# A change to a kernel

A Trainium2 kernel in Tile for eight cores. Each change is traced through the code before it is run; then its result is given, and at the end why.

## The inputs

From the reference program:

~~~python
kernel_name = 'mk_conv_preact_d1_conv_nchw256_269d1e'
_drawn_inputs = setup_float32
def setup_float32(seed: int = 0):
    np.random.seed(seed)
    _w = jnp.asarray
    def _rec_inputs():
        import jax
        import jax.numpy as jnp
        _gk = jax.random.key(0)
        x = -0.0003957 + 1 * jax.random.normal(jax.random.fold_in(_gk, 1), (16, 256, 56, 56), jnp.float32)
        return x
    x = _rec_inputs()
    def _L0_conv_setup():
        import jax, jax.numpy as jnp
        import numpy as np
        from jax import lax
        key = jax.random.key(0)
        k1, k2, k3 = jax.random.split(key, 3)
        N, Cin, H, W = (16, 256, 56, 56)
        K, Cout, ks = (4, 256, 3)
        x = jax.random.normal(k1, (N, Cin, H, W), dtype=jnp.float32)
        weight = jax.random.normal(k2, (K, Cout, Cin, ks, ks), dtype=jnp.float32)
        att_w = jax.random.normal(k3, (K, Cin), dtype=jnp.float32) * 0.02
        att_b = jnp.zeros((K,), dtype=jnp.float32)
        return {'x': x, 'weight': weight, 'att_w': att_w, 'att_b': att_b}
    _L0_conv_all = _L0_conv_setup()
    _L0_conv_in = {k: v for k, v in _L0_conv_all.items() if k in ('weight', 'att_w', 'att_b', )}
    del _L0_conv_all
    return {
        "x": x,
        "L0_conv_weight": _L0_conv_in["weight"],
        "L0_conv_att_w": _L0_conv_in["att_w"],
        "L0_conv_att_b": _L0_conv_in["att_b"],
    }
def setup_float32(seed=0):
    import zlib
    import numpy as np
    out = dict(_drawn_inputs(seed))
    spreads = {'L0_conv_att_b': (0.0, 0.319)}
    factors = {'L0_conv_att_w': 21.764}
    for name, (base, spread) in spreads.items():
        noise = np.random.default_rng([zlib.crc32(name.encode()), seed]).standard_normal(out[name].shape)
        drawn = base * np.exp(spread * noise) if base else spread * noise
        out[name] = jnp.asarray(drawn.astype(out[name].dtype))
    for name, factor in factors.items():
        out[name] = (out[name] * factor).astype(out[name].dtype)
    return out
def setup_inputs():
    return {k: jnp.asarray(v).astype(jnp.bfloat16) for k, v in setup_float32(0).items()}
~~~

## The kernel

This version passes the check below.

~~~python
import concourse.bass as bass
from concourse import mybir
from concourse.libnrt import PhysicalAddress, logical_to_physical_core_id, get_dma_mask_from_physical
BF = mybir.dt.bfloat16
F32 = mybir.dt.float32
ADD = mybir.AluOpType.add
SUB = mybir.AluOpType.subtract
MUL = mybir.AluOpType.mult
ACTF = mybir.ActivationFunctionType
POOL = mybir.EngineType.Pool
SP = mybir.EngineType.SP
PE = mybir.EngineType.PE
ACT = mybir.EngineType.Activation
DVE = mybir.EngineType.DVE
P = 128
NI = 2
HW = 56
MAXRP = 7
PITCH = 60
BLOCKS = [[7, 7, 7, 7], [7, 7, 7, 4, 3]]
RING = 5
NV = 3
EPS = 1e-5
def input_shard_spec():
    return {"x": (("core_a", "core_b", "hbm"), None, None, None)}
def kernel(tc, ins, outs):
    nc = tc.nc
    out = outs[0]
    x_d, w_d, aw_d, ab_d = ins["x"], ins["L0_conv_weight"], ins["L0_conv_att_w"], ins["L0_conv_att_b"]
    blocks = []
    for i in range(NI):
        r = 0
        for n in BLOCKS[i]:
            blocks.append((i, r, n))
            r += n
    steps = [(bi, c) for bi in range(len(blocks)) for c in range(2)]
    nsteps = len(steps)
    with (
        tc.sbuf_pool(name="const", bufs=1) as cp,
        tc.sbuf_pool(name="work", bufs=2) as wp,
        tc.psum_pool(name="ps", bufs=4) as pp,
    ):
        X = [cp.tile([P, 2, HW * HW], BF, name=f"x{i}") for i in range(NI)]
        W = [[cp.tile([P, 4, 128 * 9], BF, name=f"w{c}{h}") for h in range(2)] for c in range(2)]
        V = [cp.tile([P, 2, 4, MAXRP, PITCH], BF, name=f"v{i}") for i in range(NV)]
        U = [cp.tile([P, 2, 3, 2, 4, 128], BF, name=f"u{i}") for i in range(NI)]
        D = [cp.tile([P, 4, 128], BF, name=f"d{i}") for i in range(NI)]
        LAND = [cp.tile([P, 7, 2 * MAXRP * HW], BF, name=f"land{i}") for i in range(RING)]
        n2 = HW * HW // 2
        def load_x(i):
            for q in range(2):
                for h in (1, 0):
                    nc.sync.dma_start(
                        out=X[i][:, h, q * n2:(q + 1) * n2],
                        in_=x_d[i, h * 128:(h + 1) * 128, q * 28:(q + 1) * 28, :].rearrange("c h w -> c (h w)"),
                    )
        def load_w(c):
            for h in range(2):
                for k in range(4):
                    nc.sync.dma_start(
                        out=W[c][h][:, k, :],
                        in_=w_d[k, c * 128:(c + 1) * 128, h * 128:(h + 1) * 128, :, :].rearrange("o i a b -> o (i a b)"),
                    )
        with tc.manual_schedule(engines={SP}):
            load_x(0)
            load_w(0)
            load_w(1)
            load_x(1)
        aw = cp.tile([4, 256], BF, name="aw")
        nc.gpsimd.dma_start(out=aw[:], in_=aw_d[:, :])
        ab = cp.tile([1, 4], BF, name="ab")
        nc.gpsimd.dma_start(out=ab[:], in_=ab_d[:].rearrange("(o k) -> o k", o=1))
        ones = cp.tile([P, P], F32, name="ones")
        nc.vector.memset(ones[:], 1.0)
        dummy = cp.tile([P, 1], F32, name="dummy")
        nc.scalar.activation(out=dummy[:], in_=ones[:, 0:1], func=ACTF.Sigmoid)
        ident = cp.tile([P, P], BF, name="ident")
        nc.gpsimd.memset(ident[:], 0.0)
        nc.gpsimd.affine_select(out=ident[:], in_=ident[:], pattern=[[-1, P]], compare_op=mybir.AluOpType.not_equal,
                                fill=1.0, base=0, channel_multiplier=1)
        gmat = cp.tile([P, P], F32, name="gmat")
        nc.gpsimd.memset(gmat[:], 0.125)
        g3 = gmat[:].rearrange("p (g e) -> p g e", e=8)
        nc.gpsimd.affine_select(out=g3, in_=g3, pattern=[[-8, 16], [0, 8]], compare_op=mybir.AluOpType.is_ge,
                                fill=0.0, base=0, channel_multiplier=1)
        nc.gpsimd.affine_select(out=g3, in_=g3, pattern=[[8, 16], [0, 8]], compare_op=mybir.AluOpType.is_ge,
                                fill=0.0, base=7, channel_multiplier=-1)
        mhalf = cp.tile([P, 2], F32, name="mhalf")
        nc.gpsimd.memset(mhalf[:], -0.5)
        for v in V:
            v4 = v[:].rearrange("p h v r w -> p (h v r) w")
            nc.gpsimd.memset(v4[:, :, 0:2], 0.0)
            nc.gpsimd.memset(v4[:, :, 58:60], 0.0)
        awT = cp.tile([P, 2, 4], F32, name="awT")
        abf = cp.tile([1, 4], F32, name="abf")
        def att_consts():
            pst = pp.tile([P, 2, 512], F32, tag="ps", name="pst")
            for h in range(2):
                nc.tensor.matmul(pst[:, 0, h * 4:(h + 1) * 4], lhsT=aw[:, h * 128:(h + 1) * 128], rhs=ident[0:4, 0:4],
                                 start=True, stop=True)
            nc.vector.tensor_copy(out=awT[:].rearrange("p h k -> p (h k)"), in_=pst[:, 0, 0:8])
            nc.vector.tensor_copy(out=abf[:], in_=ab[:])
        S = {}
        def stat_tiles(i):
            S[i] = dict(
                st6=cp.tile([P, 2, 7, 6], F32, name=f"st6_{i}"), mv=cp.tile([P, 2, 2], F32, name=f"mv{i}"),
                me=cp.tile([P, 2, 2], F32, name=f"me{i}"), g=cp.tile([P, 2, 2], F32, name=f"g{i}"),
                var=cp.tile([P, 2], F32, name=f"var{i}"), sc=cp.tile([P, 2], F32, name=f"sc{i}"),
                bi=cp.tile([P, 2], F32, name=f"bi{i}"), pd=cp.tile([P, 2], F32, name=f"pd{i}"),
                pob=cp.tile([P, 2, P], F32, name=f"pob{i}"), att=cp.tile([P, 4], F32, name=f"att{i}"),
            )
        def stat(i, h, q):
            nc.vector.bn_stats(out=S[i]["st6"][:, h, q, :], in_=X[i][:, h, q * 448:(q + 1) * 448])
        def stat_end(i, h):
            t = S[i]
            mv, me = t["mv"], t["me"]
            nc.vector.bn_aggr(out=mv[:, h, :], in_=t["st6"][:, h, :, :].rearrange("p a b -> p (a b)"))
            nc.vector.tensor_copy(out=me[:, 0, h:h + 1], in_=mv[:, h, 0:1])
            nc.vector.scalar_tensor_tensor(out=me[:, 1, h:h + 1], in0=mv[:, h, 0:1], scalar=mv[:, h, 0:1], in1=mv[:, h, 1:2],
                                           op0=MUL, op1=ADD)
        def stat_act(i, h):
            acc = cp.tile([P, 2, 2], F32, name=f"acc{i}{h}")
            for q in range(2):
                junk = wp.tile([P, n2], BF, name="junk", bufs=1)
                nc.scalar.activation(out=junk[:], in_=X[i][:, h, q * n2:(q + 1) * n2], func=ACTF.Copy, scale=1.0 / (HW * HW),
                                     accum_out=acc[:, 0, q:q + 1])
                junk = wp.tile([P, n2], BF, name="junk", bufs=1)
                nc.scalar.activation(out=junk[:], in_=X[i][:, h, q * n2:(q + 1) * n2], func=ACTF.Square, scale=1.0 / HW,
                                     accum_out=acc[:, 1, q:q + 1])
            nc.vector.tensor_tensor(out=S[i]["me"][:, :, h], in0=acc[:, :, 0], in1=acc[:, :, 1], op=ADD)
        def norm_a(i):
            t = S[i]
            me, g, var = t["me"], t["g"], t["var"]
            psg = pp.tile([P, 2, 512], F32, tag="ps", name="psg")
            nc.tensor.matmul(psg[:, 0, 0:4], lhsT=gmat[:], rhs=me[:].rearrange("p a b -> p (a b)"), start=True, stop=True)
            nc.vector.tensor_copy(out=g[:].rearrange("p a b -> p (a b)"), in_=psg[:, 0, 0:4])
            nc.vector.tensor_tensor(out=var[:], in0=g[:, 0, :], in1=g[:, 0, :], op=MUL)
            nc.vector.tensor_tensor(out=var[:], in0=g[:, 1, :], in1=var[:], op=SUB)
            nc.vector.tensor_scalar(out=var[:], in0=var[:], scalar1=0.0, scalar2=EPS, op0=mybir.AluOpType.max, op1=ADD)
            nc.gpsimd.tensor_tensor(out=t["sc"][:], in0=var[:], in1=mhalf[:], op=mybir.AluOpType.pow)
            nc.vector.tensor_tensor(out=t["pd"][:], in0=me[:, 0, :], in1=g[:, 0, :], op=SUB)
        def norm_b(i):
            t = S[i]
            sc = t["sc"]
            for h in range(2):
                nc.vector.tensor_scalar(out=t["pob"][:, h, :], in0=ones[:], scalar1=t["pd"][:, h:h + 1], scalar2=sc[:, h:h + 1],
                                        op0=MUL, op1=MUL)
            nc.vector.scalar_tensor_tensor(out=t["bi"][:], in0=t["g"][:, 0, :], scalar=-1.0, in1=sc[:], op0=MUL, op1=MUL)
            psa = pp.tile([P, 2, 512], F32, tag="ps", name="psa")
            nc.tensor.matmul(psa[:, 0, 0:4], lhsT=ones[0:1, :], rhs=abf[:], start=True, stop=False)
            for h in range(2):
                nc.tensor.matmul(psa[:, 0, 0:4], lhsT=t["pob"][:, h, :], rhs=awT[:, h, :], start=False, stop=(h == 1))
            nc.scalar.activation(out=t["att"][:], in_=psa[:, 0, 0:4], func=ACTF.Sigmoid)
        def norm_c(i):
            for k in range(4):
                nc.vector.tensor_scalar(out=D[i][:, k, :], in0=ident[:], scalar1=S[i]["att"][:, k:k + 1], scalar2=0.5,
                                        op0=MUL, op1=MUL)
        def agg(i, c, kw):
            ps = pp.tile([P, 2, 512], F32, tag="ps", name="psw")
            for h in range(2):
                wv = W[c][h][:].rearrange("p k (i t) -> p k i t", t=9)
                for kh in range(3):
                    for k in range(4):
                        nc.tensor.matmul(ps[:, h, kh * 128:(kh + 1) * 128], lhsT=wv[:, k, :, kh * 3 + kw], rhs=D[i][:, k, :],
                                         start=(k == 0), stop=(k == 3))
            c0 = wp.tile([P, 2, 128], F32, name="c0")
            nc.scalar.copy(out=c0[:], in_=ps[:, :, 0:128])
            pg = ps[:, :, 0:384].rearrange("p h (g o) -> p h g o", g=3)
            for h in range(2):
                nc.scalar.mul(out=U[i][:, h, kw, c, 0:4:3, :], in_=pg[:, h, 0:3:2, :], mul=2.0)
            s = wp.tile([P, 2, 128], F32, name="s")
            nc.vector.tensor_tensor(out=s[:], in0=c0[:], in1=ps[:, :, 256:384], op=ADD)
            nc.vector.tensor_tensor(out=U[i][:, :, kw, c, 1, :], in0=s[:], in1=ps[:, :, 128:256], op=ADD)
            nc.vector.tensor_tensor(out=U[i][:, :, kw, c, 2, :], in0=s[:], in1=ps[:, :, 128:256], op=SUB)
        def xform(bi):
            i, rp0, n = blocks[bi]
            v = V[bi % NV]
            xn = wp.tile([P, 2, 2 * MAXRP + 2, HW], BF, name="xn")
            lo = 1 if rp0 == 0 else 0
            hi = 2 * n + 1 if 2 * (rp0 + n) == HW else 2 * n + 2
            if lo:
                nc.vector.memset(xn[:, :, 0, :], 0.0)
            if hi < 2 * n + 2:
                nc.vector.memset(xn[:, :, hi, :], 0.0)
            a = (2 * rp0 - 1 + lo) * HW
            for h in range(2):
                nc.vector.tensor_scalar(out=xn[:, h, lo:hi, :].rearrange("p r w -> p (r w)"),
                                        in0=X[i][:, h, a:a + (hi - lo) * HW],
                                        scalar1=S[i]["sc"][:, h:h + 1], scalar2=S[i]["bi"][:, h:h + 1], op0=MUL, op1=ADD)
            def d(j):
                return xn[:, :, j:j + 2 * n - 1:2, :]
            def o(j):
                return v[:, :, j, 0:n, 2:58]
            nc.vector.tensor_tensor(out=o(1), in0=d(1), in1=d(2), op=ADD)
            nc.vector.tensor_tensor(out=o(2), in0=d(2), in1=d(1), op=SUB)
            nc.vector.tensor_tensor(out=o(0), in0=d(0), in1=d(2), op=SUB)
            nc.vector.tensor_tensor(out=o(3), in0=d(3), in1=d(1), op=SUB)
        def conv(bi, c):
            i, rp0, rp = blocks[bi]
            v = V[bi % NV]
            n = rp * HW
            psb = pp.tile([P, 2, 512], F32, tag="ps", name="psb")
            psa = pp.tile([P, 2, 512], F32, tag="ps", name="psa2")
            for ps, slot, j in ((psb, 0, 1), (psb, 1, 2), (psa, 0, 0), (psa, 1, 3)):
                for q, (kw, h) in enumerate((kw, h) for kw in range(3) for h in range(2)):
                    nc.tensor.matmul(ps[:, slot, 0:n], lhsT=U[i][:, h, kw, c, j, :], rhs=v[:, h, j, 0:rp, 1 + kw:57 + kw],
                                     start=(q == 0), stop=(q == 5))
            m = MAXRP * HW
            a12 = wp.tile([P, 2, m], BF, name="a12")
            nc.scalar.copy(out=a12[:, :, 0:n], in_=psb[:, :, 0:n])
            a03 = wp.tile([P, 2, m], BF, name="a03")
            nc.scalar.copy(out=a03[:, :, 0:n], in_=psa[:, :, 0:n])
            tu = wp.tile([P, 2, m], BF, name="tu")
            nc.vector.tensor_tensor(out=tu[:, 0, 0:n], in0=a12[:, 0, 0:n], in1=a12[:, 1, 0:n], op=ADD)
            nc.vector.tensor_tensor(out=tu[:, 1, 0:n], in0=a12[:, 0, 0:n], in1=a12[:, 1, 0:n], op=SUB)
            r = wp.tile([P, 2, m], BF, name="r")
            nc.vector.tensor_tensor(out=r[:, :, 0:n], in0=tu[:, :, 0:n], in1=a03[:, :, 0:n], op=ADD)
            y = wp.tile([P, MAXRP, 2, HW], BF, name="y", bufs=4)
            yv = y[:, 0:rp].rearrange("p r e w -> p e r w")
            xv = X[i][:, c, 2 * rp0 * HW:2 * (rp0 + rp) * HW].rearrange("p (r e w) -> p e r w", r=rp, e=2)
            rv = r[:, :, 0:n].rearrange("p e (r w) -> p e r w", r=rp)
            nc.vector.tensor_tensor(out=yv, in0=rv, in1=xv, op=ADD)
            return y
        last_store = {}
        def ship(cc, s, y):
            bi, c = steps[s]
            i, rp0, rp = blocks[bi]
            e = 2 * rp * HW
            buf = LAND[s % RING][:, :, 0:e]
            ysrc = y[:, 0:rp].rearrange("p r e w -> p (r e w)")
            for arm in tc.SwitchCoreId([POOL, SP], n=128):
                rank = arm.logical % 8
                base = arm.logical - rank
                phys = [logical_to_physical_core_id(base + r, arm.node_id_4) for r in range(8)]
                if rank == 0:
                    if s >= RING:
                        for r in range(1, 8):
                            pa = PhysicalAddress.from_phys(phys[r], node_id=arm.node_id_4)
                            m = get_dma_mask_from_physical(phys[0], phys[r])
                            cc.remote_sem_update(cc.sems[nsteps + s], pid=pa.pnc, routing_id=pa.rid,
                                                 dma_engine_mask=m & -m, release=[LAND[s % RING][:]])
                    n = sum(bin(get_dma_mask_from_physical(phys[r], phys[0])).count("1") for r in range(1, 8))
                    cc.wait_inc(cc.sems[s], n, acquire=[buf])
                    o = out[:, c * 128:(c + 1) * 128, 2 * rp0:2 * (rp0 + rp), :].rearrange("n c h w -> c n (h w)")
                    nc.sync.dma_start(out=o[:, i, :], in_=ysrc)
                    nc.sync.dma_start(out=o[:, 2 + i:16:2, :], in_=buf)
                else:
                    pa = PhysicalAddress.from_phys(phys[0], node_id=arm.node_id_4)
                    m = get_dma_mask_from_physical(phys[rank], phys[0])
                    if s >= RING:
                        cc.wait_inc(cc.sems[nsteps + s], 1, acquire_for_writing=[LAND[s % RING][:]], block_collective=True)
                    cc.remote_dma(buf[:, rank - 1, :], ysrc, remote_sem=cc.sems[s],
                                  pid=pa.pnc, routing_id=pa.rid, dma_engine_mask=m)
        with (
            tc.collective(replica_groups=[list(range(8))], shared_outs=[t[:] for t in LAND], sems=2 * nsteps) as cc,
            tc.manual_schedule(engines={PE, ACT, DVE}),
        ):
            stat_tiles(0)
            stat_tiles(1)
            for q in range(7):
                stat(0, 0, q)
            stat_end(0, 0)
            stat_act(0, 1)
            att_consts()
            norm_a(0)
            norm_b(0)
            norm_c(0)
            xform(0)
            for kw in range(3):
                agg(0, 0, kw)
            s = 0
            y = conv(0, 0)
            ship(cc, 0, y)
            for kw in range(3):
                agg(0, 1, kw)
            xform(1)
            for s in range(1, nsteps):
                bi, c = steps[s]
                y = conv(bi, c)
                ship(cc, s, y)
                if c == 0 and bi + 1 < len(blocks):
                    if bi + 1 == 4 or bi > 0:
                        xform(bi + 1)
                if 1 <= s < 5:
                    for q in range(4 * (s - 1), min(14, 4 * s)):
                        stat(1, q // 7, q % 7)
                    if s == 4:
                        stat_end(1, 0)
                        stat_end(1, 1)
                if s == 5:
                    norm_a(1)
                    norm_b(1)
                    norm_c(1)
                if s in (5, 6, 7):
                    if s == 5:
                        agg(1, 0, 0)
                    if s == 6:
                        agg(1, 0, 1)
                        agg(1, 0, 2)
                    if s == 7:
                        for kw in range(3):
                            agg(1, 1, kw)
~~~

## The check

Each version is built for the chip and then run in the instruction-level simulator with its race detector on. The run must end, and the outputs must be finite and agree with the reference within bounds. A version can fail by a data race, a semaphore race, a deadlock, NaN or inf, wrong values, a read of memory that it has not written, or a refusal by the build. The simulator fills memory that was never written with NaN and refuses most reads of bytes that still belong to an earlier tile. Tile gives a tile its slot at its first write; tiles of one tag take their slots in the order in which the code first writes them, while other ready work may be reordered; a deadlock over slots is found when the kernel is built.

## Change 1, to the kernel above

~~~diff
--- before.py
+++ after.py
@@ -1,4 +1,4 @@
-import concourse.bass as bass
+from contextlib import ExitStack
 from concourse import mybir
 from concourse.libnrt import PhysicalAddress, logical_to_physical_core_id, get_dma_mask_from_physical
 BF = mybir.dt.bfloat16
@@ -18,7 +18,7 @@
 MAXRP = 7
 PITCH = 60
 BLOCKS = [[7, 7, 7, 7], [7, 7, 7, 4, 3]]
-RING = 5
+NL = 6
 NV = 3
 EPS = 1e-5
 def input_shard_spec():
@@ -39,28 +39,42 @@
         tc.sbuf_pool(name="const", bufs=1) as cp,
         tc.sbuf_pool(name="work", bufs=2) as wp,
         tc.psum_pool(name="ps", bufs=4) as pp,
+        ExitStack() as es,
     ):
         X = [cp.tile([P, 2, HW * HW], BF, name=f"x{i}") for i in range(NI)]
-        W = [[cp.tile([P, 4, 128 * 9], BF, name=f"w{c}{h}") for h in range(2)] for c in range(2)]
+        W = [cp.tile([P, 2, 4, 128 * 9], BF, name=f"w{c}") for c in range(2)]
         V = [cp.tile([P, 2, 4, MAXRP, PITCH], BF, name=f"v{i}") for i in range(NV)]
         U = [cp.tile([P, 2, 3, 2, 4, 128], BF, name=f"u{i}") for i in range(NI)]
         D = [cp.tile([P, 4, 128], BF, name=f"d{i}") for i in range(NI)]
-        LAND = [cp.tile([P, 7, 2 * MAXRP * HW], BF, name=f"land{i}") for i in range(RING)]
-        n2 = HW * HW // 2
+        LAND = [cp.tile([P, 7, 2 * MAXRP * HW], BF, name=f"land{i}") for i in range(NL)]
+        def landing(t, pattern):
+            return t[:].rearrange(pattern)[:, 0:7 * 2 * MAXRP * HW].rearrange("p (r e) -> p r e", r=7)
+        own = [t[:] for t in LAND]
+        freed = [landing(X[0], "p h e -> p (h e)"), landing(U[0], "p h k c j o -> p (h k c j o)"),
+                 landing(W[0], "p h k e -> p (h k e)"), landing(W[1], "p h k e -> p (h k e)")]
+        slots = own + own[0:2] + freed + own[2:6] + own[0:2]
+        grants = {6: (own[0:1], 2), 7: (own[1:2], 3), 8: (freed[0:2], 7), 10: (freed[2:4], 9), 12: (own[2:6], 9),
+                  16: (own[0:2], 10)}
+        gsem = {st: nsteps + j for j, st in enumerate(grants)}
+        lsem = nsteps + len(grants)
+        NQ = 4
+        nq = HW * HW // NQ
         def load_x(i):
-            for q in range(2):
-                for h in (1, 0):
+            for q in range(NQ):
+                for h in ((0, 1) if q < 3 else (1, 0)):
                     nc.sync.dma_start(
-                        out=X[i][:, h, q * n2:(q + 1) * n2],
-                        in_=x_d[i, h * 128:(h + 1) * 128, q * 28:(q + 1) * 28, :].rearrange("c h w -> c (h w)"),
+                        out=X[i][:, h, q * nq:(q + 1) * nq],
+                        in_=x_d[i, h * 128:(h + 1) * 128, q * 14:(q + 1) * 14, :].rearrange("c h w -> c (h w)"),
                     )
         def load_w(c):
             for h in range(2):
                 for k in range(4):
                     nc.sync.dma_start(
-                        out=W[c][h][:, k, :],
+                        out=W[c][:, h, k, :],
                         in_=w_d[k, c * 128:(c + 1) * 128, h * 128:(h + 1) * 128, :, :].rearrange("o i a b -> o (i a b)"),
                     )
+        cc = es.enter_context(tc.collective(replica_groups=[list(range(8))], shared_outs=[t[:] for t in (*LAND, *W, X[0], U[0])],
+                                            sems=lsem + 1))
         with tc.manual_schedule(engines={SP}):
             load_x(0)
             load_w(0)
@@ -103,31 +117,44 @@
         S = {}
         def stat_tiles(i):
             S[i] = dict(
-                st6=cp.tile([P, 2, 7, 6], F32, name=f"st6_{i}"), mv=cp.tile([P, 2, 2], F32, name=f"mv{i}"),
+                st6=cp.tile([P, 2, 8, 6], F32, name=f"st6_{i}"), mv=cp.tile([P, 2, 2], F32, name=f"mv{i}"),
                 me=cp.tile([P, 2, 2], F32, name=f"me{i}"), g=cp.tile([P, 2, 2], F32, name=f"g{i}"),
                 var=cp.tile([P, 2], F32, name=f"var{i}"), sc=cp.tile([P, 2], F32, name=f"sc{i}"),
                 bi=cp.tile([P, 2], F32, name=f"bi{i}"), pd=cp.tile([P, 2], F32, name=f"pd{i}"),
                 pob=cp.tile([P, 2, P], F32, name=f"pob{i}"), att=cp.tile([P, 4], F32, name=f"att{i}"),
             )
-        def stat(i, h, q):
-            nc.vector.bn_stats(out=S[i]["st6"][:, h, q, :], in_=X[i][:, h, q * 448:(q + 1) * 448])
-        def stat_end(i, h):
+        def stat(i, h, q, n):
+            nc.vector.bn_stats(out=S[i]["st6"][:, h, q, :], in_=X[i][:, h, q * n:(q + 1) * n])
+        def stat_end(i, h, n):
             t = S[i]
             mv, me = t["mv"], t["me"]
-            nc.vector.bn_aggr(out=mv[:, h, :], in_=t["st6"][:, h, :, :].rearrange("p a b -> p (a b)"))
+            nc.vector.bn_aggr(out=mv[:, h, :], in_=t["st6"][:, h, 0:n, :].rearrange("p a b -> p (a b)"))
             nc.vector.tensor_copy(out=me[:, 0, h:h + 1], in_=mv[:, h, 0:1])
             nc.vector.scalar_tensor_tensor(out=me[:, 1, h:h + 1], in0=mv[:, h, 0:1], scalar=mv[:, h, 0:1], in1=mv[:, h, 1:2],
                                            op0=MUL, op1=ADD)
-        def stat_act(i, h):
-            acc = cp.tile([P, 2, 2], F32, name=f"acc{i}{h}")
-            for q in range(2):
-                junk = wp.tile([P, n2], BF, name="junk", bufs=1)
-                nc.scalar.activation(out=junk[:], in_=X[i][:, h, q * n2:(q + 1) * n2], func=ACTF.Copy, scale=1.0 / (HW * HW),
-                                     accum_out=acc[:, 0, q:q + 1])
-                junk = wp.tile([P, n2], BF, name="junk", bufs=1)
-                nc.scalar.activation(out=junk[:], in_=X[i][:, h, q * n2:(q + 1) * n2], func=ACTF.Square, scale=1.0 / HW,
-                                     accum_out=acc[:, 1, q:q + 1])
-            nc.vector.tensor_tensor(out=S[i]["me"][:, :, h], in0=acc[:, :, 0], in1=acc[:, :, 1], op=ADD)
+        def stats_first():
+            t = S[0]
+            acc = cp.tile([P, 2, NQ], F32, name="acc")
+            for q in range(NQ - 1):
+                xq = X[0][:, 1, q * nq:(q + 1) * nq]
+                junk = wp.tile([P, nq], BF, name="junk", bufs=1)
+                nc.scalar.activation(out=junk[:], in_=xq, func=ACTF.Copy, scale=1.0 / (HW * HW), accum_out=acc[:, 0, q:q + 1])
+                junk = wp.tile([P, nq], BF, name="junk", bufs=1)
+                nc.scalar.activation(out=junk[:], in_=xq, func=ACTF.Square, scale=1.0 / HW, accum_out=acc[:, 1, q:q + 1])
+            h = nq // 2
+            for q in range(6):
+                stat(0, 0, q, h)
+            for q in range(6, 8):
+                stat(0, 1, q, h)
+            mv = t["mv"]
+            nc.vector.bn_aggr(out=mv[:, 1, :], in_=t["st6"][:, 1, 6:8, :].rearrange("p a b -> p (a b)"))
+            nc.vector.scalar_tensor_tensor(out=mv[:, 1, 1:2], in0=mv[:, 1, 0:1], scalar=mv[:, 1, 0:1], in1=mv[:, 1, 1:2],
+                                           op0=MUL, op1=ADD)
+            nc.vector.tensor_scalar(out=acc[:, :, 3], in0=mv[:, 1, :], scalar1=1.0 / NQ, scalar2=None, op0=MUL)
+            for q in range(6, 8):
+                stat(0, 0, q, h)
+            stat_end(0, 0, 8)
+            nc.vector.tensor_reduce(out=t["me"][:, :, 1:2], in_=acc[:], axis=mybir.AxisListType.X, op=ADD)
         def norm_a(i):
             t = S[i]
             me, g, var = t["me"], t["g"], t["var"]
@@ -155,23 +182,25 @@
             for k in range(4):
                 nc.vector.tensor_scalar(out=D[i][:, k, :], in0=ident[:], scalar1=S[i]["att"][:, k:k + 1], scalar2=0.5,
                                         op0=MUL, op1=MUL)
-        def agg(i, c, kw):
+        def agg(i, c, t):
             ps = pp.tile([P, 2, 512], F32, tag="ps", name="psw")
-            for h in range(2):
-                wv = W[c][h][:].rearrange("p k (i t) -> p k i t", t=9)
+            for q in range(2):
+                h, kw = divmod(2 * t + q, 3)
+                wv = W[c][:, h].rearrange("p k (i t) -> p k i t", t=9)
                 for kh in range(3):
                     for k in range(4):
-                        nc.tensor.matmul(ps[:, h, kh * 128:(kh + 1) * 128], lhsT=wv[:, k, :, kh * 3 + kw], rhs=D[i][:, k, :],
+                        nc.tensor.matmul(ps[:, q, kh * 128:(kh + 1) * 128], lhsT=wv[:, k, :, kh * 3 + kw], rhs=D[i][:, k, :],
                                          start=(k == 0), stop=(k == 3))
+            u = U[i][:].rearrange("p h k c j o -> p (h k) c j o")[:, 2 * t:2 * t + 2, c]
             c0 = wp.tile([P, 2, 128], F32, name="c0")
             nc.scalar.copy(out=c0[:], in_=ps[:, :, 0:128])
             pg = ps[:, :, 0:384].rearrange("p h (g o) -> p h g o", g=3)
-            for h in range(2):
-                nc.scalar.mul(out=U[i][:, h, kw, c, 0:4:3, :], in_=pg[:, h, 0:3:2, :], mul=2.0)
+            for q in range(2):
+                nc.scalar.mul(out=u[:, q, 0:4:3, :], in_=pg[:, q, 0:3:2, :], mul=2.0)
             s = wp.tile([P, 2, 128], F32, name="s")
             nc.vector.tensor_tensor(out=s[:], in0=c0[:], in1=ps[:, :, 256:384], op=ADD)
-            nc.vector.tensor_tensor(out=U[i][:, :, kw, c, 1, :], in0=s[:], in1=ps[:, :, 128:256], op=ADD)
-            nc.vector.tensor_tensor(out=U[i][:, :, kw, c, 2, :], in0=s[:], in1=ps[:, :, 128:256], op=SUB)
+            nc.vector.tensor_tensor(out=u[:, :, 1, :], in0=s[:], in1=ps[:, :, 128:256], op=ADD)
+            nc.vector.tensor_tensor(out=u[:, :, 2, :], in0=s[:], in1=ps[:, :, 128:256], op=SUB)
         def xform(bi):
             i, rp0, n = blocks[bi]
             v = V[bi % NV]
@@ -184,9 +213,13 @@
                 nc.vector.memset(xn[:, :, hi, :], 0.0)
             a = (2 * rp0 - 1 + lo) * HW
             for h in range(2):
-                nc.vector.tensor_scalar(out=xn[:, h, lo:hi, :].rearrange("p r w -> p (r w)"),
-                                        in0=X[i][:, h, a:a + (hi - lo) * HW],
-                                        scalar1=S[i]["sc"][:, h:h + 1], scalar2=S[i]["bi"][:, h:h + 1], op0=MUL, op1=ADD)
+                xo = xn[:, h, lo:hi, :].rearrange("p r w -> p (r w)")
+                xi = X[i][:, h, a:a + (hi - lo) * HW]
+                sc, bb = S[i]["sc"][:, h:h + 1], S[i]["bi"][:, h:h + 1]
+                if bi == 0 and h == 0:
+                    nc.vector.tensor_scalar(out=xo, in0=xi, scalar1=sc, scalar2=bb, op0=MUL, op1=ADD)
+                else:
+                    nc.scalar.activation(out=xo, in_=xi, func=ACTF.Identity, scale=sc, bias=bb)
             def d(j):
                 return xn[:, :, j:j + 2 * n - 1:2, :]
             def o(j):
@@ -202,7 +235,7 @@
             psb = pp.tile([P, 2, 512], F32, tag="ps", name="psb")
             psa = pp.tile([P, 2, 512], F32, tag="ps", name="psa2")
             for ps, slot, j in ((psb, 0, 1), (psb, 1, 2), (psa, 0, 0), (psa, 1, 3)):
-                for q, (kw, h) in enumerate((kw, h) for kw in range(3) for h in range(2)):
+                for q, (kw, h) in enumerate((kw, h) for h in range(2) for kw in range(3)):
                     nc.tensor.matmul(ps[:, slot, 0:n], lhsT=U[i][:, h, kw, c, j, :], rhs=v[:, h, j, 0:rp, 1 + kw:57 + kw],
                                      start=(q == 0), stop=(q == 5))
             m = MAXRP * HW
@@ -222,81 +255,75 @@
             nc.vector.tensor_tensor(out=yv, in0=rv, in1=xv, op=ADD)
             return y
         last_store = {}
-        def ship(cc, s, y):
+        def ship(s, y):
             bi, c = steps[s]
             i, rp0, rp = blocks[bi]
-            e = 2 * rp * HW
-            buf = LAND[s % RING][:, :, 0:e]
+            buf = slots[s][:, :, 0:2 * rp * HW]
             ysrc = y[:, 0:rp].rearrange("p r e w -> p (r e w)")
             for arm in tc.SwitchCoreId([POOL, SP], n=128):
                 rank = arm.logical % 8
                 base = arm.logical - rank
                 phys = [logical_to_physical_core_id(base + r, arm.node_id_4) for r in range(8)]
                 if rank == 0:
-                    if s >= RING:
-                        for r in range(1, 8):
-                            pa = PhysicalAddress.from_phys(phys[r], node_id=arm.node_id_4)
-                            m = get_dma_mask_from_physical(phys[0], phys[r])
-                            cc.remote_sem_update(cc.sems[nsteps + s], pid=pa.pnc, routing_id=pa.rid,
-                                                 dma_engine_mask=m & -m, release=[LAND[s % RING][:]])
                     n = sum(bin(get_dma_mask_from_physical(phys[r], phys[0])).count("1") for r in range(1, 8))
                     cc.wait_inc(cc.sems[s], n, acquire=[buf])
                     o = out[:, c * 128:(c + 1) * 128, 2 * rp0:2 * (rp0 + rp), :].rearrange("n c h w -> c n (h w)")
                     nc.sync.dma_start(out=o[:, i, :], in_=ysrc)
                     nc.sync.dma_start(out=o[:, 2 + i:16:2, :], in_=buf)
+                    for st, (bufs, after) in grants.items():
+                        if after == s:
+                            for r in range(1, 8):
+                                pa = PhysicalAddress.from_phys(phys[r], node_id=arm.node_id_4)
+                                m = get_dma_mask_from_physical(phys[0], phys[r])
+                                cc.remote_sem_update(cc.sems[gsem[st]], pid=pa.pnc, routing_id=pa.rid, dma_engine_mask=m & -m,
+                                                     release=bufs, local_sem=cc.sems[lsem])
+                    if s == nsteps - 1:
+                        cc.wait_inc(cc.sems[lsem], 7 * len(grants), block_collective=True)
                 else:
                     pa = PhysicalAddress.from_phys(phys[0], node_id=arm.node_id_4)
                     m = get_dma_mask_from_physical(phys[rank], phys[0])
-                    if s >= RING:
-                        cc.wait_inc(cc.sems[nsteps + s], 1, acquire_for_writing=[LAND[s % RING][:]], block_collective=True)
+                    if s in grants:
+                        cc.wait_inc(cc.sems[gsem[s]], 1, acquire_for_writing=grants[s][0], block_collective=True)
                     cc.remote_dma(buf[:, rank - 1, :], ysrc, remote_sem=cc.sems[s],
                                   pid=pa.pnc, routing_id=pa.rid, dma_engine_mask=m)
-        with (
-            tc.collective(replica_groups=[list(range(8))], shared_outs=[t[:] for t in LAND], sems=2 * nsteps) as cc,
-            tc.manual_schedule(engines={PE, ACT, DVE}),
-        ):
+        with tc.manual_schedule(engines={PE, ACT, DVE}):
             stat_tiles(0)
             stat_tiles(1)
-            for q in range(7):
-                stat(0, 0, q)
-            stat_end(0, 0)
-            stat_act(0, 1)
+            stats_first()
             att_consts()
             norm_a(0)
             norm_b(0)
             norm_c(0)
-            xform(0)
-            for kw in range(3):
-                agg(0, 0, kw)
-            s = 0
-            y = conv(0, 0)
-            ship(cc, 0, y)
-            for kw in range(3):
-                agg(0, 1, kw)
-            xform(1)
+            for t in range(3):
+                agg(0, 0, t)
+                if t == 0:
+                    xform(0)
+            ship(0, conv(0, 0))
+            for t in range(3):
+                agg(0, 1, t)
             for s in range(1, nsteps):
                 bi, c = steps[s]
                 y = conv(bi, c)
-                ship(cc, s, y)
-                if c == 0 and bi + 1 < len(blocks):
-                    if bi + 1 == 4 or bi > 0:
-                        xform(bi + 1)
-                if 1 <= s < 5:
-                    for q in range(4 * (s - 1), min(14, 4 * s)):
-                        stat(1, q // 7, q % 7)
-                    if s == 4:
-                        stat_end(1, 0)
-                        stat_end(1, 1)
+                ship(s, y)
+                if s <= 5:
+                    for q in range(3 * (s - 1), min(14, 3 * s)):
+                        stat(1, q // 7, q % 7, 448)
+                if c == 1 and bi + 1 < len(blocks) and bi < 3:
+                    xform(bi + 1)
                 if s == 5:
+                    stat_end(1, 0, 7)
+                    stat_end(1, 1, 7)
                     norm_a(1)
+                if s == 6:
                     norm_b(1)
                     norm_c(1)
-                if s in (5, 6, 7):
-                    if s == 5:
-                        agg(1, 0, 0)
-                    if s == 6:
-                        agg(1, 0, 1)
-                        agg(1, 0, 2)
-                    if s == 7:
-                        for kw in range(3):
-                            agg(1, 1, kw)
+                    xform(4)
+                if s == 7:
+                    for t in range(3):
+                        agg(1, 0, t)
+                if s == 8:
+                    for t in range(3):
+                        agg(1, 1, t)
+                    xform(5)
+                if s > 8 and c == 0 and bi + 1 < len(blocks):
+                    xform(bi + 1)
~~~

### Trace

1. The hunks in order.
- The `bass` import goes and `ExitStack` comes in. `RING = 5` becomes `NL = 6`.
- `W` becomes one tile per c, `[P, 2, 4, 1152]`. `LAND` gets 6 tiles. `slots`, `grants`, `gsem`, `lsem` and landing views over X[0], U[0], W[0], W[1] are new.
- `load_x` runs in quarters. The collective opens before the loads, with more `shared_outs` and `lsem + 1` semaphores.
- `st6` grows to 8 groups. `stats_first` replaces `stat_act`.
- `agg` pairs (h, kw) by `divmod`. `xform` moves most normalisation to ScalarE. `conv` sums h outermost.
- `ship` uses `slots` and batched grants with `local_sem`. The main loop moves the xform, norm and agg calls.

2. Names. No line still uses `bass.`, `RING` or `n2`, and `last_store` was already idle. `es` is the last context entered, so the collective closes before the pools.

3. Slots. The blocks are four for i=0 and five for i=1, so `nsteps` = 18. `slots` has 6+2+4+4+2 = 18 entries: s0-5 own0-5, s6-7 own0-1, s8 X0, s9 U0, s10 W0, s11 W1, s12-15 own2-5, s16-17 own0-1. A landing view needs 7*784 = 5488 elements. X0 has 6272, U0 has 6144 and W has 9216, so each view stays inside its tile.

4. Does a grant let peers overwrite bytes that rank 0 still needs? Grant 8 is issued in `ship(7)`. The last X0 read is `xv` in conv step 7, which lies past the 5488 elements of the landing view, and the last U0 read is that conv's matmuls; both are written earlier, and the reads of the lent bytes are covered by `release=bufs`. Later, `xform(4)` reads X[1] and `agg(1, ..)` writes U[1]. Grant 10 is issued in `ship(9)`, and the last W read is `agg(1, 1, t)` in the s == 8 branch, before it. Own0 for s6 is granted after 2, when its store of s0 is already written. Own1 for s7 is granted after 3, its store being s1. Own2-5 were stored at s2-5 and granted after 9. Own0-1 were stored at s6-7 and granted after 10. All the releases follow the last uses.

5. Do the sends without a wait of their own stay ordered? Step 9 uses U0, named in grant 8's buffers. Step 11 uses W1, in grant 10. Steps 13-15 are in grant 12 and 17 is in grant 16. The earlier wait in the sender's sequence names each buffer with `acquire_for_writing` and `block_collective=True`, so these writes follow it.

6. Can the grants form a cycle? Rank 0 reaches grant 8 after `sems[7]`; sending step 7 needs only grant 7, issued after step 3. Grants 10 and 12 follow `sems[9]`, which needs only grant 8. Grant 16 follows `sems[10]`, which needs grant 10. Every grant precedes its first user, with no edge back. The Pool `pow` of `norm_a(1)` is written between ships 5 and 6, and those ships need nothing from it.

7. Semaphores. Data uses 0-17, `gsem` 18-23 and `lsem` 24, so 25 in all fits `sems=lsem + 1`. Each `gsem` gets one increment per receiver (single-bit mask) and each waits for 1. `lsem` has 7*6 = 42 updates and one wait for 42 after the last ship on rank 0. All grants have `after` at most 10, so they have been issued by then. One local increment per update is what the wait assumes; the helper's body is not printed.

8. Space, with 32-byte padding. X 25088, W 36864, V 20160, U 24576, D 2048, LAND 65856: 174592. Small constants (aw 512, ab 32, ones 512, dummy 32, ident 256, gmat 512, mhalf, awT, abf 96): 1952. Statistics 2*(384 + 1024 + 8*32) = 3328, acc 32. The const pool is 179904. Work: junk 1568, c0 and s 4096, xn 7168, a12, a03, tu, r 12544, y 6272: 31648. The total is 211552. The Trainium skill's SBUF page leaves about 208 KiB after the DMA scratch. About 1,200 bytes remain: it fits, narrowly.

9. Statistics. For channel half 1, ScalarE covers quarters 0-2 into `acc[:, :, 0:3]`, with sums over 3136. Groups 6 and 7 at 392 elements cover 2352..3136. `bn_aggr` gives mean and var, the next line forms var + mean², and 1/NQ scales both into `acc[:, :, 3]`. A quarter's mean over 4 is its sum over 3136, so the reduce gives mean and second moment in `me[:, :, 1:2]`. Half 0 uses groups 0-7, all written before `stat_end(0, 0, 8)`. For image 1, s=1..5 run q 0-2, 3-5, 6-8, 9-11, 12-13: all 14, and `stat_end(1, h, 7)` reads only `0:7`. No unwritten column is read.

10. `agg`. t=0: (0,0),(0,1); t=1: (0,2),(1,0); t=2: (1,1),(1,2). The flattened (h k) slice `2 * t:2 * t + 2` names the same pairs, and h and k merge evenly. Each q writes its own bank. Its kh groups run one after another, so a later group's flag clearing touches only finished sums. `conv` contracts the same six (kw, h) pairs, reordered.

11. `xform` timing. xform(1) at s=1 precedes conv s=2. xform(2) is at s=3 and xform(3) at s=5. xform(4) at s=6 follows `norm_b(1)` and writes V[1], last read at step 3. xform(5) at s=8 takes V[2], last read at step 5. xform(6), (7), (8) come at s=10, 12, 14, each before its convs and after its V tile's last use. `agg(1, 0)` at s=7 precedes conv 8, and `agg(1, 1)` at s=8 precedes conv 9.

12. Is the new ScalarE operation legal and in a workable order? `Identity` takes fp32 `[P,1]` scale and bias from SBUF; the Trainium skill's ScalarE page allows per-partition pointers for both. `sc` and `bi` are written in norm_a and norm_b before any use. In the fixed ACT order, xform(0) follows agg(0,0,0)'s copies, which need only PE, so nothing waits on itself.

13. Opening the collective early makes X0, W and U0 shared outputs before local loads (X0, W) and `agg`'s writes (U0) fill them. Peers' first writes to those tiles wait for grants 8 and 10, so the loads and remote writes are ordered.

14. Weighing. No certain fault is found. The riskiest access is the remote write into X0 and U0 at steps 8 and 9. It is closed by `release=bufs` in `ship(7)` together with the senders' `wait_inc` under `block_collective=True`. The remaining doubts are the narrow space margin and the unprinted `local_sem` counting. A pass is the forecast.

Verdict before the run: it passes the check (chance of passing: 80 in 100).

### Result

The version passed the check.

## Why change 1 passed

A near version failed with a data race:

~~~text
concourse.bass_interp.WorkerRaceCondition: Worker process crashed during simulation: 1 (exit code 1)
Worker 1 raised bass_rust.RaceCondition: Multi-core race on w1_106: prior op issued by core 0, current op issued by core 1 (detected on core 0)
WRITE(w1_106) without proper synchronization with prior op READ(w1_106) which is core 0 PE instruction #877, but this WRITE is only synchronized with core 0 PE instructions through #822.
Prior Instruction I-6356 :  PE Ldweights wait:S[DMAHOSTGEN0_88]>=48 in=[dt.bfloat16@w1_106_set:[[9216, 128], [9, 128]]] tile_size=(128, 128) tile_position=(0, 0)  layer=timed_kernel
[cut]
~~~

From that version to this one:

~~~diff
--- before.py
+++ after.py
@@ -54,5 +54,5 @@
                  landing(W[0], "p h k e -> p (h k e)"), landing(W[1], "p h k e -> p (h k e)")]
         slots = own + own[0:2] + freed + own[2:6] + own[0:2]
-        grants = {6: (own[0:1], 2), 7: (own[1:2], 3), 8: (freed[0:2], 7), 10: (freed[2:4], 8), 12: (own[2:6], 9),
+        grants = {6: (own[0:1], 2), 7: (own[1:2], 3), 8: (freed[0:2], 7), 10: (freed[2:4], 9), 12: (own[2:6], 9),
                   16: (own[0:2], 10)}
         gsem = {st: nsteps + j for j, st in enumerate(grants)}
~~~

The new scheme lends dead input tiles to the peers as landing buffers. The point that the near version broke is W[1], which step 11 overwrites remotely under grant 10. On rank 0 the last readers of W[1] are the `agg(1, 1, t)` calls in the `if s == 8:` branch, written after `ship(8, ...)` and before `ship(9, ...)`. The deciding line is `10: (freed[2:4], 9)`: the signal carrying `release=bufs` goes out in `ship(9)`, after all those reads, and the senders hold their writes with `acquire_for_writing=grants[s][0], block_collective=True`.

The near version had 8 in place of 9. Its message names the pair: core 0's PE Ldweights I-6356, instruction #877, reads `w1_106` with `[9, 128]`, the stride of `wv[:, k, :, kh * 3 + kw]`. Core 1's write is ordered only through PE #822. A signal issued in `ship(8)` cannot cover reads written after it. W[0] was not the tile reported; its last readers, `agg(1, 0, t)` at `s == 7`, precede `ship(8)` in both versions.

The rule, that a release orders only the accesses traced before it, follows from the message with the code; the body of `remote_sem_update` is not printed. Behaviour on a chip: not run.

The trace in hindsight. Step 4 decided it: it set grant 10's issue in `ship(9)` against `agg(1, 1, t)` at `s == 8`, the pair the near version broke. Its word "Later" is wrong for `xform(4)`, which is written at `s == 6`, before the grant in `ship(7)`; it reads X[1], so the conclusion stands.

Step 6 has false words. "Rank 0 reaches grant 8 after `sems[7]`": that `wait_inc` only declares a count, and grant 8 waits for accesses to X0 and U0. "Grants 10 and 12 follow `sems[9]`": 10 waits for the W reads, 12 for the stores behind `sems[2]` to `sems[5]`. "Grant 16 follows `sems[10]`": it follows the stores behind `sems[6]` and `sems[7]`. "needs only grant 7": step 6's blocking wait on grant 6 also holds step 7's send. "which needs only grant 8" is false in the same way: the blocking waits on grants 6 and 7 also hold step 9's send. There is still no cycle.

The result settles the narrow space margin and, in the simulator, the `local_sem` count of 42, which step 7 rested on an unprinted body.

To carry over. When a dead input tile is lent to other cores as a landing buffer, find its last local reader in program order and check that the releasing signal is issued after it, tile by tile.
